# A change to a kernel

A Trainium2 kernel in raw Bass. Each change is traced through the code before it is run; then its result is given, and at the end why.

## The inputs

From the reference program:

~~~python
kernel_name = 'mk_flamingo_gated_d1_seqx_r4_070a16'
~~~

The reference program's inputs, by name, type and shape:

~~~text
x: float32 [16, 112, 256]
ctx_1024: float32 [16, 375, 256]
mask_BxS2_if0: int32 [16, 375]
g_xattn: float32 [1]
g_ffn: float32 [1]
L0_xattn_Wq: float32 [256, 256]
L0_xattn_Wk: float32 [256, 256]
L0_xattn_Wv: float32 [256, 256]
L0_xattn_Wo: float32 [256, 256]
L0_xattn_bo: float32 [256]
L0_ffn_ln_w: float32 [256]
L0_ffn_ln_b: float32 [256]
L0_ffn_router_w: float32 [256, 8]
L0_ffn_gate_w: float32 [8, 256, 512]
L0_ffn_up_w: float32 [8, 256, 512]
L0_ffn_down_w: float32 [8, 512, 256]
L0_ffn_sh_gate: float32 [256, 512]
L0_ffn_sh_up: float32 [256, 512]
L0_ffn_sh_down: float32 [512, 256]
~~~

## The kernel

This version passes the check below. Parts that the changes do not touch are left out, as marked.

~~~python
from contextlib import ExitStack
import concourse.bass as bass
from concourse import mybir
F32 = mybir.dt.float32
BF16 = mybir.dt.bfloat16
I32 = mybir.dt.int32
U32 = mybir.dt.uint32
ALU = mybir.AluOpType
ACT = mybir.ActivationFunctionType
AX = mybir.AxisListType
B, S, D = 16, 112, 256
NK = 375
H, HD = 16, 16
E, FF = 8, 512
EPS = 1e-5
P = 128
T = B * S
KC = D // P
FC = FF // P
# ... lines 20 to 31 left out
G, GB = 4, 4
GT = GB * S
# ... lines 34 to 36 left out
def build(nc, x, ctx, g_xattn, g_ffn, Wq, Wk, Wv, Wo, bo, ln_w, ln_b, router_w, gate_w, up_w, down_w,
          sh_gate, sh_up, sh_down, out):
    stack = ExitStack()
    with stack:
        def sem(name):
            return stack.enter_context(nc.semaphore(name))
        def sb(name, shape, dt=F32, scope=stack):
            return scope.enter_context(nc.sbuf_tensor(name, shape, dt))
        def bank(name, n=1):
            return stack.enter_context(nc.psum_tensor(name, [P, n * 512], F32))
        def need(eng, s, count):
            if not (isinstance(count, int) and count <= 0):
                eng.wait_ge(s, count)
# ... lines 50 to 58 left out
        ed = sb("ed", [P, E, FC, D])
        sg = sb("sg", [P, KC, FF])
        su = sb("su", [P, KC, FF])
        sd = sb("sd", [P, FC, D])
        rw = sb("rw", [P, KC, E])
        lnw = sb("lnw", [S, D])
        lnb = sb("lnb", [S, D])
# ... lines 66 to 73 left out
        rstd2 = sb("rstd2", [S, B])
# ... lines 75 to 77 left out
        lower = sb("lower", [S, S])
        ones = sb("ones", [S, P])
        iota_e = sb("iota_e", [S, E])
        iota_t = sb("iota_t", [P, TILES])
        start_t = sb("start_t", [P, TILES])
        raw = ExitStack()
# ... lines 84 to 90 stand in the diff
        kp = sb("kp", [P, 2, PARTS, NK], BF16, scope=s1)
        kr = sb("kr", [P, 2, NK], scope=s1)
        vst = [sb(f"vst{p}", [P, 3, H, VW], scope=s1) for p in range(2)]
        wkT = sb("wkT", [P, KC, D], scope=s1)
# ... lines 95 to 106 left out
        pT = [sb(f"pT{hh}", [P, 3, HQ], scope=s1) for hh in range(2)]
        turned = sb("turned", [P, NB, 32], scope=s1)
        rec = sb("rec", [P, NB], scope=s1)
        scaled = sb("scaled", [P, NB, 32], scope=s1)
# ... lines 111 to 116 stand in the diff
        silu = [sb(f"silu{p}", [P, GT], scope=s2) for p in range(2)]
        hT = sb("hT", [P, FC, GT], scope=s2)
        lgT = sb("lgT", [E, GT], scope=s2)
        lg = sb("lg", [S, GB, E], scope=s2)
        top = sb("top", [S, GB], scope=s2)
        score = sb("score", [S, GB], scope=s2)
        eq = sb("eq", [S, GB, E], scope=s2)
        pick = sb("pick", [S, GB], scope=s2)
        hot = sb("hot", [S, B, E], scope=s2)
        before = sb("before", [S, B + 1, E], scope=s2)
        tot = sb("tot", [P, E], scope=s2)
        tot_i = sb("tot_i", [P, E], I32, scope=s2)
        ntile = sb("ntile", [P, E], scope=s2)
        upto = sb("upto", [P, E], scope=s2)
        first_row = sb("first_row", [P, E], scope=s2)
        passed = sb("passed", [P, TILES * E], scope=s2)
        texp = sb("texp", [P, TILES], scope=s2)
        texp_i = sb("texp_i", [P, TILES], I32, scope=s2)
        rank = sb("rank", [S, B, E], scope=s2)
        pos = sb("pos", [S, B], scope=s2)
        pos_i = sb("pos_i", [S, B], U32, scope=s2)
        xs = [sb(f"xs{p}", [P, XROW], scope=s2) for p in range(2)]
        who = [sb(f"who{p}", [P, 1], U32, scope=s2) for p in range(2)]
        xsT = sb("xsT", [P, KC, P], scope=s2)
        gact = sb("gact", [P, FF], scope=s2)
        hrow = sb("hrow", [P, FF], scope=s2)
        hrT = sb("hrT", [P, FC, P], scope=s2)
        resid = [sb(f"resid{p}", [P, D], scope=s2) for p in range(2)]
        orow = [sb(f"orow{p}", [P, D], scope=s2) for p in range(2)]
        s2.close()
        pair = bank("pair", 2)
        single = [bank(f"single{n}") for n in range(2, 8)]
        b0, b1 = pair[:, 0:512], pair[:, 512:1024]
        b2, b3, b4, b5, b6, b7 = (s[:, :] for s in single)
# ... lines 151 to 161 left out
        st_ok = sem("st_ok")
# ... lines 163 to 183 left out
        wo_done, x2_ok = sem("wo_done"), sem("x2_ok")
# ... lines 185 to 187 left out
        xft_done, xft_a, xft_v = sem("xft_done"), sem("xft_a"), sem("xft_v")
        lgT_done, lgT_ok, lg_done = sem("lgT_done"), sem("lgT_ok"), sem("lg_done")
        rt = sem("rt")
        tanh_top, score_ok, xe_ok = sem("tanh_top"), sem("score_ok"), sem("xe_ok")
        g_done, u_done, silu_ok, h_ok = sem("g_done"), sem("u_done"), sem("silu_ok"), sem("h_ok")
        dn_done, y_ok, resid_out = sem("dn_done"), sem("y_ok"), sem("resid_out")
        rank_done, rk = sem("rank_done"), sem("rk")
# ... lines 195 to 204 left out
        def stats(ve, first, cols=slice(0, B)):
            me, mo = st[:, cols, 1], st[:, cols, 4]
            ve_, vo = st[:, cols, 2], st[:, cols, 5]
            nc.vector.tensor_tensor(mean[:, cols], me, mo, ALU.add).then_inc(lnv, 1)
            nc.vector.tensor_tensor(tmp[:, cols], me, mo, ALU.subtract).then_inc(lnv, 1)
            nc.vector.tensor_tensor(var[:, cols], ve_, vo, ALU.add).then_inc(lnv, 1)
            ve.wait_ge(lnv, first + 3)
            nc.vector.tensor_scalar(mean[:, cols], mean[:, cols], 0.5, None, ALU.mult).then_inc(lnv, 1)
            nc.vector.tensor_tensor(tmp[:, cols], tmp[:, cols], tmp[:, cols], ALU.mult).then_inc(lnv, 1)
            nc.vector.tensor_scalar(var[:, cols], var[:, cols], 1.0 / D, None, ALU.mult).then_inc(lnv, 1)
            ve.wait_ge(lnv, first + 6)
            nc.vector.scalar_tensor_tensor(out=var[:, cols], in0=tmp[:, cols], scalar=0.25, in1=var[:, cols],
                                           op0=ALU.mult, op1=ALU.add).then_inc(lnv, 1)
        STATS_STEPS = 7
        block = stack.enter_context(nc.Block())
        def exists(b):
            return not isinstance(b, int) or b < B
        @block.sync
        def _(sp):
            def load_ctx(b, p):
                src = ctx[bass.ds(b, 1)]
# ... lines 226 to 241 left out
            for dst, src in ((bo_b, bo), (lnw, ln_w), (lnb, ln_b)):
                sp.dma_start(dst[:, :], src.rearrange("(a d) -> a d", a=1).broadcast_to([S, D])).then_inc(small_in, 16)
            for n, gate in enumerate((g_xattn, g_ffn)):
                sp.dma_start(gates[:, n:n + 1], gate.rearrange("(a d) -> a d", a=1).broadcast_to([P, 1])).then_inc(small_in, 16)
            def store_keys(b, o):
                sp.wait_ge(k3_ok, 2 * b + o + 1)
                sp.dma_start(k_dram[bass.ds(b, 1), o].rearrange("a t d e k -> (d e) (a t) k"), kp[:, o, :, :])\
                    .then_inc(k_out[o], 16)
            def load_stack(b, p, hh):
                need(sp, sc_done, 6 * b - 12 + 3 * hh + 3)
                sp.wait_ge(k_out[hh], 16 * b + 16)
                src = k_dram[bass.ds(b, 1), hh]
# ... lines 254 to 258 left out
                sp.dma_start(qst[p][0:ROWS, hh * HQ:(hh + 1) * HQ].rearrange("p (e q) -> p e q", q=S),
                             q_dram[hh, :, :, :, bass.ds(b * S, S)].rearrange("t d e q -> (t d) e q"))\
# ... lines 261 to 278 left out
            for p in range(2):
                for o in range(2):
                    sp.wait_ge(q_out[p][o], 16 * NPAIR * G // 2)
            sp.wait_ge(fill_ok, 3)
            with sp.Fori(0, TILES) as t:
                sp.dma_start(xs_dram[bass.ds(t * P, P), :], zrow[:, :]).then_inc(zero_out, 16)
# ... lines 285 to 292 left out
            def expert(e):
                for dst, w in ((eu, up_w), (ed, down_w)):
                    sp.dma_start(dst[:, bass.ds(e, 1), :, :],
                                 w[bass.ds(e, 1)].rearrange("e (k p) f -> p e k f", p=P)).then_inc(exp_in, 16)
# ... lines 297 to 306 left out
            for dst, w in ((sg, sh_gate), (su, sh_up), (sd, sh_down), (rw, router_w)):
                weight(dst[:, :, :], w).then_inc(sh_in, 16)
            sp.wait_ge(x2_ok, B)
            sp.wait_ge(zero_out, 16 * TILES)
            with sp.Fori(0, E) as e:
                sp.dma_start(eg[:, bass.ds(e, 1), :, :],
                             gate_w[bass.ds(e, 1)].rearrange("e (k p) f -> p e k f", p=P)).then_inc(exp_in, 16)
            out_rows = resid_dram.rearrange("(b s) d -> s b d", s=S)
            for g in range(G):
                sp.wait_ge(y_ok, 2 * g + 2)
                sp.dma_start(out_rows[:, GB * g:GB * g + GB, :], xall[:, GB * g:GB * g + GB, :]).then_inc(resid_out, 16)
            def load_rows(t, p):
                need(sp, xst_done, t - 1)
                need(sp, who_ok, t - 1)
                sp.dma_start(xs[p][:, :], xs_dram[bass.ds(t * P, P), :]).then_inc(xs_in[p], 16)
# ... lines 322 to 329 left out
        def _(pe):
            def tr(out_, in_, n):
                return nc.tensor.transpose(out_, in_, ident[0:n, 0:n])
            pe.wait_ge(ident_ok, 1)
            def turn_weight(n, out_bank):
                for k in range(KC):
                    for o in range(KC):
                        mm = tr(out_bank[:, k * D + o * P:k * D + (o + 1) * P], wraw[:, n, o, k * P:(k + 1) * P], P)
                mm.then_inc(wT_done, 1)
            pe.wait_ge(wk_in, 16)
            turn_weight(0, b0)
            def turn_ctx(b, p, i, k):
# ... lines 342 to 344 left out
                for c, (k0, n) in enumerate(KEY_CHUNKS):
                    mm = tr((b4, b5)[k][:, k0:k0 + n], cin[p][0:n, c, k * P:(k + 1) * P], n)
                mm.then_inc(ct_done, 1)
            def project_k(b, p, o):
                pe.wait_ge(ct_a, b + 1)
                pe.wait_ge(ct_v, b + 1)
                need(pe, kr_ok, 2 * b - 2 + o + 1)
                for k in range(KC):
                    mm = nc.tensor.matmul((b4, b5)[o][:, 0:NK], wkT[:, k, o * P:(o + 1) * P], ctxT[p][:, k, 0:NK],
                                          start=(k == 0), stop=(k == KC - 1))
                mm.then_inc(kmm, 1)
            def project_v(b, p, chunks, keys):
                o = chunks[0] // 2
                need(pe, kr_ok, keys)
                for c in chunks:
                    k0, n = KEY_CHUNKS[c]
                    for k in range(KC):
                        mm = nc.tensor.matmul((b4, b5)[o][0:n, (c % 2) * D:(c % 2 + 1) * D],
                                              ctxT[p][:, k, k0:k0 + n], wvT[:, k, :],
                                              start=(k == 0), stop=(k == KC - 1))
                mm.then_inc(vmm, 1)
# ... lines 366 to 368 left out
            turn_weight(1, b1)
            pe.wait_ge(wT_ok, 1)
            for o in range(2):
                project_k(0, 0, o)
# ... lines 373 to 376 left out
            turn_weight(2, b2)
            pe.wait_ge(wox_ok, 1)
            for g in range(4):
                for o in range(KC):
# ... lines 381 to 388 stand in the diff
                    need(pe, (xt_a, xt_v)[k], g)
                    for i in range(GB):
                        mm = tr((b6, b7)[k][:, i * S:(i + 1) * S], xn[:, i, k * P:(k + 1) * P], S)
                    mm.then_inc(xt_done, 1)
            def project_q(g, o):
# ... lines 394 to 396 left out
                for k in range(KC):
                    mm = nc.tensor.matmul((b0, b1, b2, b3)[2 * (g % 2) + o][:, 0:GT], wqT[:, k, o * P:(o + 1) * P],
                                          xnT[g % 2][:, k, :], start=(k == 0), stop=(k == KC - 1))
                mm.then_inc(qmm, 1)
# ... lines 401 to 406 stand in the diff
                for o in range(2):
                    project_q(g, o)
            def max_scores(b, p, heads):
                for h in heads:
# ... lines 411 to 413 left out
                    nc.tensor.matmul((b2, b3)[h % 2][0:S, 0:NK], qst[p][0:ROWS, h * S:(h + 1) * S],
                                     kst[p][0:ROWS, h * NK:(h + 1) * NK], start=True, stop=True).then_inc(smax, 1)
            def turn_max(b, p, hh):
                pe.wait_ge(mp_ok, 2 * b + hh + 1)
                need(pe, mt_ok, 2 * b + hh)
                need(pe, x2_ok, b - 2 + hh)
                for h in range(HH):
                    hd = hh * HH + h
                    mm = nc.tensor.transpose(b7.bitcast(BF16)[ROWS:STACK, h * S:(h + 1) * S], mparts[:, hd, :],
                                             identb[0:S, 0:S])
                mm.then_inc(mt_done, 1)
            def scores(b, p, hh, c):
# ... lines 426 to 430 left out
                for h in range(HH):
                    hd = hh * HH + h
                    at = (h // 4) * 512 + (h % 4) * S
                    mm = nc.tensor.matmul(pair[:, at:at + S], kst[p][:, hd * NK + k0:hd * NK + k0 + P],
# ... lines 435 to 450 left out
            def output(b, turns):
                pe.wait_ge(att_ok, b + 1)
                pe.wait_ge(mt_ok, turns)
                for g in range(4):
                    mm = nc.tensor.matmul(b7[0:S, 0:D], att[:, g * S:(g + 1) * S], woT[:, g, :],
                                          start=(g == 0), stop=(g == 3))
                mm.then_inc(wo_done, 1)
            def batch(b, p, i, first=False):
# ... lines 459 to 469 left out
                if exists(b + 2):
                    project_k(b + 2, p, 0)
                scores(b, p, 0, 1)
                maxima(4, 5)
                if exists(b + 2):
                    project_k(b + 2, p, 1)
                scores(b, p, 0, 2)
                maxima(6, 7)
                if nxt:
                    project_v(b + 1, 1 - p, (0, 1), keys)
                scores(b, p, 1, 0)
                maxima(8, 9)
                if nxt:
                    turn_max(b + 1, 1 - p, 0)
                    project_v(b + 1, 1 - p, (2,), keys + 1)
# ... lines 485 to 492 left out
                maxima(14, 15)
                if exists(b + 3):
                    turn_ctx(b + 3, 1 - p, i + 1 + p, 1)
# ... lines 496 to 504 stand in the diff
            for k in range(KC):
                turn_ctx(2, 0, 1, k)
                max_scores(0, 0, (12 + 2 * k, 13 + 2 * k))
# ... lines 508 to 515 left out
            values(B - 1, 1, 1)
            def turn_xf(g):
                pe.wait_ge(xfb_ok, g + 1)
                need(pe, y_ok, 2 * g - 2)
# ... lines 520 to 526 stand in the diff
                pe.wait_ge(xft_v, g + 1)
                need(pe, rt, ROUTER_STEPS * (g - 1) + 1)
                for k in range(KC):
                    mm = nc.tensor.matmul(b2[0:E, 0:GT], rw[:, k, :], xfT[:, k, bass.ds(GT * g, GT)],
# ... lines 531 to 593 stand in the diff
            pe.wait_ge(v_v, B)
            pe.wait_ge(const_ok, 4)
            for g in range(G):
                group(g, last=(g == G - 1))
            def expert_of(t):
                return nc.tensor.value_load(texp_i[0:1, bass.ds(t, 1)], min_val=0, max_val=E - 1)
            def turn_rows(t, p, i):
                pe.wait_ge(xs_in[p], 16 * i + 16)
                need(pe, xst_ok, t)
                for k in range(KC):
                    mm = tr(b0[:, k * P:(k + 1) * P], xs[p][:, k * P:(k + 1) * P], P)
                mm.then_inc(xst_done, 1)
            def tile_product(w, e, out_bank, done):
                for k in range(KC):
                    mm = nc.tensor.matmul(out_bank, xsT[:, k, :], w[:, bass.ds(e, 1), k, :].rearrange("p a f -> p (a f)"),
                                          start=(k == 0), stop=(k == KC - 1))
                mm.then_inc(done, 1)
            def turn_hidden(t):
                pe.wait_ge(hrow_ok, t + 1)
                need(pe, hrt_ok, t)
                for f in range(FC):
                    mm = tr(b1[:, f * P:(f + 1) * P], hrow[:, f * P:(f + 1) * P], P)
                mm.then_inc(ht_done, 1)
            def tile_down(t, e):
                pe.wait_ge(hrt_ok, t + 1)
                need(pe, orow_ok, t)
                for f in range(FC):
                    mm = nc.tensor.matmul(b7[:, 0:D], hrT[:, f, :], ed[:, bass.ds(e, 1), f, :].rearrange("p a d -> p (a d)"),
                                          start=(f == 0), stop=(f == FC - 1))
                mm.then_inc(dt_done, 1)
            def tile(t, p, i, first=False, last=False):
# ... lines 625 to 632 left out
                if not last:
# ... lines 634 to 636 left out
            pe.wait_ge(y_ok, 2 * G)
            pe.wait_ge(rk, RANK_STEPS)
# ... lines 639 to 647 left out
            tile(TILES - 1, 0, TILES // 2, last=True)
# ... lines 649 to 651 left out
        def _(act):
# ... lines 653 to 663 left out
            put_weight(0, wkT, b0)
# ... lines 665 to 668 left out
            def first_part(b, o):
                act.wait_ge(kmm, 2 * b + o + 1)
                need(act, k_out[o], 16 * b)
                copy(kp[:, o, 0, :], (b4, b5)[o][:, 0:NK]).then_inc(k1_ok, 1)
            def second_part(b, o):
                act.wait_ge(kr_ok, 2 * b + o + 1)
                copy(kp[:, o, 1, :], kr[:, o, :]).then_inc(k2_ok, 1)
# ... lines 676 to 681 left out
            copy(wvT[:, :, :].rearrange("p k d -> p (k d)"), b1).then_inc(wT_ok, 1)
            for o in range(2):
                first_part(0, o)
            put_ctx(1, 1)
# ... lines 686 to 695 stand in the diff
                act.wait_ge(xt_done, 2 * g + 1)
                need(act, qmm, 2 * g - 2)
                copy(xnT[g % 2][:, 0, :], b6[:, 0:GT]).then_inc(xt_a, 1)
            def q_first(g, o):
                act.wait_ge(qmm, 2 * g + o + 1)
                need(act, q_out[g % 2][o], 16 * NPAIR * (g // 2))
                copy(qp[g % 2][o][:, 0, :], (b0, b1, b2, b3)[2 * (g % 2) + o][:, 0:GT]).then_inc(q1_ok, 1)
            def q_second(g, o):
# ... lines 704 to 711 stand in the diff
                q_second(g, 0)
                q_second(g, 1)
            def exps(b, hh, c):
                n = KEY_CHUNKS[c][1]
# ... lines 716 to 721 left out
            def put_max(b, p, hh):
                act.wait_ge(mt_done, 2 * b + hh + 1)
                need(act, sc_done, 6 * b - 12 + 3 * hh + 3)
                copy(qst[p][ROWS:STACK, hh * HQ:(hh + 1) * HQ], b7.bitcast(BF16)[ROWS:STACK, 0:HQ])\
                    .then_inc(mt_ok, 1)
            def batch(b, p):
# ... lines 728 to 730 left out
                if exists(b + 2):
                    first_part(b + 2, 0)
                exps(b, 0, 1)
                if exists(b + 2):
                    second_part(b + 2, 0)
                    first_part(b + 2, 1)
                exps(b, 0, 2)
                if exists(b + 2):
                    second_part(b + 2, 1)
# ... lines 740 to 751 left out
            act.wait_ge(q3_ok, 2 * G)
            for p in range(2):
                for o in range(2):
                    act.wait_ge(q_out[p][o], 16 * NPAIR * G // 2)
# ... lines 756 to 762 left out
            def put_xf(g):
                act.wait_ge(xft_done, 2 * g + 1)
                copy(xfT[:, 0, bass.ds(GT * g, GT)], b0[:, 0:GT]).then_inc(xft_a, 1)
            def silu_chunk(g, f):
                n = FC * g + f
                act.wait_ge(g_done, n + 1)
                need(act, h_ok, n - 1)
# ... lines 770 to 774 left out
            def group(g, last=False):
                silu_chunk(g, 0)
                silu_chunk(g, 1)
                if not last:
# ... lines 779 to 781 left out
                if not last:
# ... lines 783 to 785 left out
            for g in range(G):
                group(g, last=(g == G - 1))
            def put_rows(t):
                act.wait_ge(xst_done, t + 1)
                copy(xsT[:, :, :].rearrange("p k n -> p (k n)"), b0[:, 0:D]).then_inc(xst_ok, 1)
            def tile(t, last=False):
# ... lines 792 to 794 left out
                if not last:
# ... lines 796 to 800 left out
            tile(TILES - 1, last=True)
        @block.vector
        def _(ve):
# ... lines 804 to 807 left out
            def put_wo():
                ve.wait_ge(woT_done, 1)
                for n in range(2):
                    nc.vector.tensor_copy(woT[:, 2 * n:2 * n + 2, :].rearrange("p g d -> p (g d)"), (b3, b7)[n])\
                        .then_inc(woT_ok, 1)
            def spread_wo():
                ve.wait_ge(w2_in, 32)
                ve.wait_ge(fill_ok, 1)
                for o in range(KC):
                    last = nc.vector.tensor_copy(woX[:, o, :, :, 0, :],
                                                 wraw[:, 3, o, :].rearrange("p (g j d) -> p g j d", g=4, j=4))
                last.then_inc(wox_ok, 1)
# ... lines 820 to 823 left out
            def rest(b, o):
                ve.wait_ge(k1_ok, 2 * b + o + 1)
                need(ve, k3_ok, 2 * b - 1 + o)
                nc.vector.tensor_tensor(kr[:, o, :], (b4, b5)[o][:, 0:NK], kp[:, o, 0, :], ALU.subtract).then_inc(kr_ok, 1)
# ... lines 828 to 832 left out
            def statistics(b):
                nc.vector.bn_stats(st[:, bass.ds(b, 1), :].rearrange("p a n -> p (a n)"),
                                   xall[:, bass.ds(b, 1), :].rearrange("p a n -> p (a n)")).then_inc(st_ok, 1)
# ... lines 836 to 839 left out
            for o in range(2):
                rest(0, o)
            for b in range(4, 8):
                statistics(b)
            put_ctx(1, 1)
            for b in range(8, B):
                statistics(b)
# ... lines 847 to 855 stand in the diff
                    b = GB * g + i
                    nc.vector.tensor_scalar(xn[:, i, :], xall[:, b, :], mean[:, b:b + 1], rstd[:, b:b + 1],
                                            ALU.subtract, ALU.mult).then_inc(xn_ok, 1)
            def put_x(g):
                ve.wait_ge(xt_done, 2 * g + 2)
                need(ve, qmm, 2 * g - 2)
                nc.vector.tensor_copy(xnT[g % 2][:, 1, :], b7[:, 0:GT]).then_inc(xt_v, 1)
            def q_rest(g, o):
                ve.wait_ge(q1_ok, 2 * g + o + 1)
                need(ve, q3_ok, 2 * g - 1 + o)
                nc.vector.tensor_tensor(qr[o][:, :], (b0, b1, b2, b3)[2 * (g % 2) + o][:, 0:GT], qp[g % 2][o][:, 0, :],
# ... lines 867 to 877 stand in the diff
                for h in heads:
                    ve.wait_ge(smax, 16 * b + h + 1)
                    if h % HH == 0:
                        need(ve, mp_ok, 2 * b - 1 + h // HH)
                    nc.vector.tensor_reduce(negmax[:, h:h + 1], (b2, b3)[h % 2][0:S, 0:NK], AX.X, ALU.max,
                                            negate=True).then_inc(red, 1)
            def split_max(b, hh):
                own = slice(hh * HH, (hh + 1) * HH)
# ... lines 886 to 901 left out
            def add_attention(b):
                ve.wait_ge(wo_done, b + 1)
                xb = xall[:, bass.ds(b, 1), :].rearrange("p a n -> p (a n)")
                nc.vector.scalar_tensor_tensor(out=xb, in0=b7[0:S, 0:D], scalar=tanhs[0:S, 0:1], in1=xb,
                                               op0=ALU.mult, op1=ALU.add).then_inc(x2_ok, 1)
                ve.wait_ge(x2_ok, b + 1)
                nc.vector.bn_stats(st[:, bass.ds(b, 1), :].rearrange("p a n -> p (a n)"), xb).then_inc(st_ok, 1)
            def batch(b, p, first=False):
# ... lines 910 to 916 left out
                if exists(b + 2):
                    rest(b + 2, 0)
# ... lines 919 to 922 left out
                if exists(b + 2):
                    rest(b + 2, 1)
# ... lines 925 to 951 left out
            def normalise(g):
                need(ve, base_ok, g)
                for i in range(GB):
# ... lines 955 to 964 stand in the diff
                if b == B - GB + 1:
                    ve.wait_ge(st_ok, 2 * B - GB)
                    stats(ve, STATS_STEPS, slice(0, B - GB))
                if b == B - 2:
# ... lines 969 to 974 stand in the diff
                nc.vector.tensor_copy(xfT[:, 1, bass.ds(GT * g, GT)], b1[:, 0:GT]).then_inc(xft_v, 1)
            def put_logits(g):
                ve.wait_ge(lgT_done, g + 1)
                nc.vector.tensor_copy(lgT[:, :], b2[0:E, 0:GT]).then_inc(lgT_ok, 1)
            def router(g):
                n = ROUTER_STEPS * g
                ve.wait_ge(lg_done, g + 1)
                nc.vector.tensor_copy(lg[:, :, :].rearrange("p b e -> p (b e)"), b2[0:S, GT:GT + GB * E]).then_inc(rt, 1)
# ... lines 983 to 985 left out
                nc.vector.tensor_tensor(eq[:, :, :], lg[:, :, :], top[:, :, None].broadcast_to([S, GB, E]), ALU.is_equal)\
                    .then_inc(rt, 1)
                ve.wait_ge(rt, n + 3)
                nc.vector.scalar_tensor_tensor(out=eq[:, :, :], in0=eq[:, :, :], scalar=-float(E),
                                               in1=iota_e[:, None, :].broadcast_to([S, GB, E]),
                                               op0=ALU.mult, op1=ALU.add).then_inc(rt, 1)
# ... lines 992 to 994 left out
                nc.vector.scalar_tensor_tensor(out=hot[:, bass.ds(GB * g, GB), :],
                                               in0=iota_e[:, None, :].broadcast_to([S, GB, E]), scalar=-float(E),
                                               in1=pick[:, :, None].broadcast_to([S, GB, E]),
                                               op0=ALU.add, op1=ALU.is_equal).then_inc(rt, 1)
                for i in range(GB):
                    ve.wait_ge(rt, n + 6 + i)
                    b = GB * g + i
                    nc.vector.tensor_tensor(before[:, bass.ds(b + 1, 1), :], before[:, bass.ds(b, 1), :],
                                            hot[:, bass.ds(b, 1), :], ALU.add).then_inc(rt, 1)
                ve.wait_ge(tanh_top, g + 1)
                nc.vector.tensor_scalar(score[:, :], score[:, :], 0.5, 0.5, ALU.mult, ALU.add).then_inc(score_ok, 1)
# ... lines 1006 to 1012 stand in the diff
                ve.wait_ge(silu_ok, n + 1)
                ve.wait_ge(u_done, n + 1)
                if f == 0:
                    need(ve, dn_done, 2 * g)
                nc.vector.tensor_tensor(hT[:, f, :], silu[f % 2][:, :], (b4, b6)[f % 2][:, 0:GT], ALU.mult).then_inc(h_ok, 1)
            def add_shared(g, j):
                ve.wait_ge(dn_done, 2 * g + j + 1)
                if j == 0:
                    ve.wait_ge(base_ok, g + 1)
                xb = xall[:, GB * g + 2 * j:GB * g + 2 * j + 2, :]
                nc.vector.scalar_tensor_tensor(out=xb, in0=(b7, b0)[j][0:S, :].rearrange("p (a n) -> p a n", a=2),
# ... lines 1024 to 1030 stand in the diff
                                        start_t[:, None, :].broadcast_to([P, E, TILES]), ALU.is_gt).then_inc(rk, 1)
                ve.wait_ge(rk, 2)
                nc.vector.tensor_reduce(ntile[:, :], by_expert, AX.X, ALU.add).then_inc(rk, 1)
                ve.wait_ge(rk, 3)
                nc.vector.tensor_copy(upto[:, 0:1], ntile[:, 0:1]).then_inc(rk, 1)
                for e in range(1, E):
                    ve.wait_ge(rk, 3 + e)
                    nc.vector.tensor_tensor(upto[:, e:e + 1], upto[:, e - 1:e], ntile[:, e:e + 1], ALU.add).then_inc(rk, 1)
                ve.wait_ge(rk, 11)
                nc.vector.tensor_tensor(first_row[:, :], upto[:, :], ntile[:, :], ALU.subtract).then_inc(rk, 1)
                by_tile = passed[:, :].rearrange("p (t e) -> p t e", e=E)
                nc.vector.tensor_tensor(by_tile, iota_t[:, :, None].broadcast_to([P, TILES, E]),
# ... lines 1043 to 1049 stand in the diff
                nc.vector.tensor_reduce(texp[:, :], by_tile, AX.X, ALU.add).then_inc(rk, 1)
                ve.wait_ge(rk, 16)
                nc.vector.tensor_reduce(pos[:, :], rank[:, :, :], AX.X, ALU.add).then_inc(rk, 1)
                nc.vector.tensor_scalar(texp_i[:, :], texp[:, :], float(E - 1), None, ALU.min).then_inc(rk, 1)
                ve.wait_ge(rk, 17)
# ... lines 1055 to 1073 stand in the diff
                hidden(g, 2)
                if g + 1 < G:
                    put_logits(g + 1)
                hidden(g, 3)
# ... lines 1078 to 1087 stand in the diff
                ve.wait_ge(ut_done, t + 1)
                need(ve, ht_done, t)
                nc.vector.tensor_tensor(hrow[:, :], gact[:, :], b4, ALU.mult).then_inc(hrow_ok, 1)
            def put_hidden(t):
                ve.wait_ge(ht_done, t + 1)
                need(ve, dt_done, t)
                nc.vector.tensor_copy(hrT[:, :, :].rearrange("p f n -> p (f n)"), b1).then_inc(hrt_ok, 1)
            def finish_rows(t, p, i):
# ... lines 1096 to 1098 left out
                nc.vector.scalar_tensor_tensor(out=orow[p][:, :], in0=b7[:, 0:D], scalar=tanhs[:, 1:2], in1=resid[p][:, :],
                                               op0=ALU.mult, op1=ALU.add).then_inc(orow_ok, 1)
# ... lines 1101 to 1113 left out
        def _(pool):
            nc.gpsimd.memset(ident[:, :], 0.0).then_inc(ident_z, 1)
            pool.wait_ge(ident_z, 1)
            nc.gpsimd.affine_select(out=ident[:, :], in_=ident[:, :], compare_op=ALU.not_equal, fill=1.0, base=0,
# ... lines 1118 to 1122 left out
            nc.gpsimd.memset(ones[:, :], 1.0).then_inc(fill_ok, 1)
            pool.wait_ge(fill_ok, 5)
            nc.gpsimd.affine_select(out=lower[:, :], in_=ones[:, 0:S], compare_op=ALU.is_gt, fill=0.0, base=0,
                                    pattern=[[1, S]], channel_multiplier=-1).then_inc(const_ok, 1)
            for dst, first, step, n in ((iota_e, E, 1, E), (iota_t, 0, 1, TILES), (start_t, 0, P, TILES)):
                nc.gpsimd.iota(dst[:, :], pattern=[[step, n]], base=first, channel_multiplier=0,
# ... lines 1129 to 1131 left out
                need(pool, ones_k, 2 * p)
                nc.gpsimd.memset(kst[p][ROWS:STACK, :], 1.0).then_inc(ones_k, 1)
                nc.gpsimd.memset(kst[p][0:ROWS, H * NK:H * NK + 16], 0.0).then_inc(ones_k, 1)
            pool.wait_ge(ones_k, 4)
            def third_part(b, o):
                pool.wait_ge(k2_ok, 2 * b + o + 1)
                nc.gpsimd.tensor_tensor(kp[:, o, 2, :], kr[:, o, :], kp[:, o, 1, :], ALU.subtract).then_inc(k3_ok, 1)
            for b in range(2):
                for o in range(2):
                    third_part(b, o)
            pool.wait_ge(lnv, STATS_STEPS)
            pool.wait_ge(fill_ok, 4)
            nc.gpsimd.tensor_scalar(tmp[:, :], var[:, :], EPS, 1.0, ALU.add, ALU.mult).then_inc(rs_ok, 1)
            pool.wait_ge(rs_ok, 1)
            nc.gpsimd.tensor_tensor(rstd[:, :], tmp[:, :], mhalf[:, :], ALU.pow).then_inc(rs_ok, 1)
            for g in range(G):
                for o in range(2):
                    pool.wait_ge(q2_ok, 2 * g + o + 1)
                    nc.gpsimd.tensor_tensor(qp[g % 2][o][:, 2, :], qr[o][:, :], qp[g % 2][o][:, 1, :], ALU.subtract)\
                        .then_inc(q3_ok, 1)
            pool.wait_ge(ones_k, 4)
            pool.wait_ge(tanh_ok, 1)
            nc.gpsimd.tensor_scalar(bo_b[:, :], bo_b[:, :], tanhs[0:S, 0:1], 0.0, ALU.mult, ALU.add).then_inc(tb_ok, 1)
            pool.wait_ge(tb_ok, 1)
            pool.wait_ge(xn_ok, B)
            nc.gpsimd.tensor_tensor(xall[:, :, :], xall[:, :, :], bo_b[:, None, :].broadcast_to([S, B, D]),
                                    ALU.add).then_inc(xb_ok, 1)
            def rsqrt(first, cols):
# ... lines 1160 to 1162 left out
                def plus_eps(src):
                    nc.gpsimd.tensor_scalar(tmp[:, cols], src[:, cols], EPS, 1.0, ALU.add, ALU.mult).then_inc(rs_ok, 1)
                pool.wait_ge(lnv, STATS_STEPS * (2 + (first - 2) // 6))
                plus_eps(var)
                step(first + 1, rstd, tmp, mhalf, ALU.pow)
                step(first + 2, tmp, var, rstd, ALU.mult)
                step(first + 3, tmp, tmp, rstd, ALU.mult)
                pool.wait_ge(rs_ok, first + 4)
                plus_eps(tmp)
# ... lines 1172 to 1178 stand in the diff
                    .then_inc(xn2_scaled, 1)
                pool.wait_ge(xn2_scaled, g + 1)
                xg = xall[:, GB * g:GB * g + GB, :]
                nc.gpsimd.tensor_tensor(xg, xg, xn2[:, :, :], ALU.add).then_inc(base_ok, 1)
            def scale_out(b):
                pool.wait_ge(rec_ok, b + 1)
                need(pool, att_ok, b)
                nc.gpsimd.tensor_tensor(scaled[:, :, :], turned[:, :, :], rec[:, :, None].broadcast_to([P, NB, 32]),
                                        ALU.mult).then_inc(scaled_ok, 1)
            def batch(b):
                if exists(b + 2):
                    third_part(b + 2, 0)
                scale_out(b - 1)
                if exists(b + 2):
                    third_part(b + 2, 1)
            for o in range(2):
                third_part(2, o)
            batch(1)
            with pool.Fori(2, B - 2) as b:
                batch(b)
            batch(B - 2)
            rsqrt(2, slice(0, B - GB))
            shift(0)
# ... lines 1202 to 1213 stand in the diff
            pool.wait_ge(xe_ok, B)
            pool.wait_ge(s2_fill, 3)
            for b in range(B):
                nc.gpsimd.indirect_dma_start(out=xs_dram[:, :], out_offset=bass.IndirectOffsetOnAxis(ap=pos_i[:, b:b + 1], axis=0),
                                             in_=xe[:, b, :], in_offset=None).then_inc(scat, 16)
            def fetch(t):
# ... lines 1220 to 1225 left out
                nc.gpsimd.indirect_dma_start(out=resid[p][:, :], out_offset=None, in_=resid_dram[:, :],
                                             in_offset=bass.IndirectOffsetOnAxis(ap=who[p][:, 0:1], axis=0),
                                             bounds_check=T - 1, oob_is_err=False).then_inc(resid_in[p], 16)
            def store(t):
                p = t % 2
                pool.wait_ge(orow_ok, t + 1)
                nc.gpsimd.indirect_dma_start(out=out.rearrange("b s d -> (b s) d"),
                                             out_offset=bass.IndirectOffsetOnAxis(ap=who[p][:, 0:1], axis=0),
                                             in_=orow[p][:, :], in_offset=None,
                                             bounds_check=T - 1, oob_is_err=False).then_inc(out_done[p], 16)
            pool.wait_ge(resid_out, 16 * G)
# ... lines 1237 to 1262 left out
~~~

## The check

Each version is built for the chip and then run in the instruction-level simulator with its race detector on. The run must end, and the outputs must be finite and agree with the reference within bounds. A version can fail by a data race, a semaphore race, a deadlock, NaN or inf, wrong values, a read of memory that it has not written, or a refusal by the build. The simulator fills memory that was never written with NaN and refuses most reads of bytes that still belong to an earlier tile. The race detector takes semaphore waits and drains, with what follows from them, as order. Queue order serves between TensorE's matmuls and transposes, except in the row-tile case below; on another engine it does not order a compute instruction's write after an earlier compute instruction's read, whatever the distance. It also counts as data races, when nothing orders them, two engines on one PSUM bank and 32-partition quadrant, reads included; two matmuls from different row tiles of one tiling mode into one bank and quadrant; and two Pool instructions in which different Q7 cores both read or both write the same 16 partitions, the cores being counted from each operand's start partition. A wait on an engine's compute instruction covers its earlier compute instructions. Most reads of SBUF or PSUM bytes last written under another tensor's name are refused, padding included.

## Change 1, to the kernel above

~~~diff
--- before.py
+++ after.py
@@ -84,7 +84,7 @@
         wraw = sb("wraw", [P, 4, KC, D], scope=raw)
         raw.close()
         xn2 = sb("xn2", [S, GB, D])
-        xf = sb("xf", [S, GB, D])
+        xf0 = sb("xf0", [S, GB, D])
         s1 = ExitStack()
         cin = [sb(f"cin{p}", [P, 3, D], scope=s1) for p in range(2)]
         ctxT = [sb(f"ctxT{p}", [P, KC, NK + 1], scope=s1) for p in range(2)]
@@ -111,6 +111,7 @@
         att = sb("att", [P, 4 * S], scope=s1)
         s1.close()
         s2 = ExitStack()
+        xf = [xf0, sb("xf1", [S, GB, D], scope=s2)]
         eg = sb("eg", [P, E, KC, FF], scope=s2)
         xfT = sb("xfT", [P, KC, T], scope=s2)
         xe = sb("xe", [S, B, XROW], scope=s2)
@@ -381,8 +382,6 @@
                     mm = tr((b3, b7)[g // 2][:, (g % 2) * D + o * P:(g % 2) * D + (o + 1) * P],
                             woX[:, o, g].rearrange("p j two d -> p (j two d)"), P)
             mm.then_inc(woT_done, 1)
-            for o in range(2):
-                project_k(1, 1, o)
             def turn_x(g):
                 pe.wait_ge(xn_ok, GB * (g + 1))
                 for k in range(KC):
@@ -401,6 +400,8 @@
             pe.wait_ge(wT_ok, 3)
             pe.wait_ge(woT_ok, 2)
             turn_x(0)
+            for o in range(2):
+                project_k(1, 1, o)
             for g in range(G):
                 if g + 1 < G:
                     turn_x(g + 1)
@@ -496,9 +497,9 @@
                 values(b, p, 0)
             pe.wait_ge(ones_k, 4)
             pe.wait_ge(turn_base, 1)
+            project_v(0, 0, (0, 1), 3)
             pe.wait_ge(qr_ok, 2 * G)
             max_scores(0, 0, (0, 1, 2, 3))
-            project_v(0, 0, (0, 1), 3)
             max_scores(0, 0, (4, 5, 6, 7))
             project_v(0, 0, (2,), 4)
             max_scores(0, 0, (8, 9, 10, 11))
@@ -520,7 +521,7 @@
                 for k in range(KC):
                     need(pe, (xft_a, xft_v)[k], g)
                     for i in range(GB):
-                        mm = tr((b0, b1)[k][:, i * S:(i + 1) * S], xf[:, i, k * P:(k + 1) * P], S)
+                        mm = tr((b0, b1)[k][:, i * S:(i + 1) * S], xf[g % 2][:, i, k * P:(k + 1) * P], S)
                     mm.then_inc(xft_done, 1)
             def router_logits(g):
                 pe.wait_ge(xft_a, g + 1)
@@ -531,63 +532,59 @@
                                           start=(k == 0), stop=(k == KC - 1))
                 mm.then_inc(lgT_done, 1)
             def turn_logits(g):
+                pe.wait_ge(lgT_ok, g + 1)
                 for i in range(GB):
                     mm = tr(b2[0:S, GT + i * E:GT + (i + 1) * E], lgT[:, i * S:(i + 1) * S], E)
                 mm.then_inc(lg_done, 1)
-            def gate_up(g, f, last=False):
+            def gate_up(g, f):
                 n = FC * g + f
                 for w, banks, free, done in ((sg, (b3, b5), silu_ok, g_done), (su, (b4, b6), h_ok, u_done)):
                     need(pe, free, n - 1)
-                    if f == FC - 1 and w is su and not last:
-                        pe.wait_ge(lgT_ok, g + 2)
                     for k in range(KC):
                         mm = nc.tensor.matmul(banks[f % 2][:, 0:GT], w[:, k, f * P:(f + 1) * P],
                                               xfT[:, k, bass.ds(GT * g, GT)], start=(k == 0), stop=(k == KC - 1))
                     mm.then_inc(done, 1)
-            def down(g, last=False):
-                pe.wait_ge(h_ok, FC * g + FC)
-                for j in range(2):
-                    need(pe, y_ok, 2 * g - 1 + j)
-                    if j == 0 and last:
-                        pe.wait_ge(rk, 14)
-                    if j == 0 and isinstance(g, int) and g == 0:
-                        pe.wait_ge(x2_ok, B)
-                    for i in range(2):
-                        for f in range(FC):
-                            at = (2 * j + i) * S
-                            mm = nc.tensor.matmul((b7, b0)[j][0:S, i * D:(i + 1) * D], hT[:, f, at:at + S], sd[:, f, :],
-                                                  start=(f == 0), stop=(f == FC - 1))
-                    mm.then_inc(dn_done, 1)
+            def down(g, j):
+                need(pe, y_ok, 2 * g - 1 + j)
+                if g == 0 and j == 0:
+                    pe.wait_ge(x2_ok, B)
+                for i in range(2):
+                    for f in range(FC):
+                        if j == 0 and i == 0:
+                            pe.wait_ge(h_ok, FC * g + f + 1)
+                        at = (2 * j + i) * S
+                        mm = nc.tensor.matmul((b7, b0)[j][0:S, i * D:(i + 1) * D], hT[:, f, at:at + S], sd[:, f, :],
+                                              start=(f == 0), stop=(f == FC - 1))
+                mm.then_inc(dn_done, 1)
             def ranks():
                 pe.wait_ge(rt, ROUTER_STEPS * G)
-                pe.wait_ge(y_ok, 2 * (G - 1) - 1)
-                nc.tensor.matmul(b7[0:S, 0:B * E], lower[:, :], hot[:, :, :].rearrange("p b e -> p (b e)"),
+                nc.tensor.matmul(b2[0:S, 0:B * E], lower[:, :], hot[:, :, :].rearrange("p b e -> p (b e)"),
                                  start=True, stop=False)
-                nc.tensor.matmul(b7[0:S, 0:B * E], ones[:, 0:S], before[:, 0:B, :].rearrange("p b e -> p (b e)"),
+                nc.tensor.matmul(b2[0:S, 0:B * E], ones[:, 0:S], before[:, 0:B, :].rearrange("p b e -> p (b e)"),
                                  start=False, stop=True)
-                nc.tensor.matmul(b7[:, B * E:(B + 1) * E], ones[:, :], before[:, B, :], start=True, stop=True)\
+                nc.tensor.matmul(b2[:, B * E:(B + 1) * E], ones[:, :], before[:, B, :], start=True, stop=True)\
                     .then_inc(rank_done, 1)
             def group(g, last=False):
                 gate_up(g, 0)
-                if last:
-                    ranks()
                 gate_up(g, 1)
                 if not last:
                     turn_xf(g + 1)
                 gate_up(g, 2)
                 if not last:
                     router_logits(g + 1)
-                gate_up(g, 3, last)
+                gate_up(g, 3)
                 if not last:
                     turn_logits(g + 1)
-                down(g, last)
+                down(g, 0)
+                if g == G - 2:
+                    ranks()
+                down(g, 1)
             pe.wait_ge(exp_ok, 6 * B)
             pe.wait_ge(red, H * B)
             turn_xf(0)
             pe.wait_ge(sh_in, 64)
             router_logits(0)
             output(B - 1, 2 * B)
-            pe.wait_ge(lgT_ok, 1)
             turn_logits(0)
             pe.wait_ge(turned_ok, B)
             pe.wait_ge(v_a, B)
@@ -686,10 +683,6 @@
             for o in range(2):
                 second_part(0, o)
             put_weight(2, wqT, b2)
-            for o in range(2):
-                first_part(1, o)
-            for o in range(2):
-                second_part(1, o)
             act.wait_ge(small_in, 80)
             nc.scalar.activation(tanhs[:, :], gates[:, :], ACT.Tanh).then_inc(tanh_ok, 1)
             def put_x(g):
@@ -704,8 +697,13 @@
                 act.wait_ge(qr_ok, 2 * g + o + 1)
                 copy(qp[g % 2][o][:, 1, :], qr[o][:, :]).then_inc(q2_ok, 1)
             put_x(0)
+            for o in range(2):
+                first_part(1, o)
+            put_x(1)
+            for o in range(2):
+                second_part(1, o)
             for g in range(G):
-                if g + 1 < G:
+                if 0 < g < G - 1:
                     put_x(g + 1)
                 q_first(g, 0)
                 q_first(g, 1)
@@ -847,9 +845,6 @@
             ve.wait_ge(st_ok, B)
             stats(ve, 0)
             spread_wo()
-            for o in range(2):
-                rest(1, o)
-            put_wo()
             def norm_x(g):
                 need(ve, xt_done, 2 * g)
                 for i in range(GB):
@@ -867,11 +862,16 @@
                                         ALU.subtract).then_inc(qr_ok, 1)
             ve.wait_ge(rs_ok, 2)
             norm_x(0)
+            put_wo()
             put_x(0)
+            norm_x(1)
+            for o in range(2):
+                rest(1, o)
             for g in range(G):
                 if g + 1 < G:
-                    norm_x(g + 1)
                     put_x(g + 1)
+                if g + 2 < G:
+                    norm_x(g + 2)
                 for o in range(2):
                     q_rest(g, o)
             def maxima(b, heads):
@@ -955,10 +955,12 @@
                     b = GB * g + i
                     nc.vector.tensor_scalar(xn2[:, i, :], xall[:, b, :], mean[:, b:b + 1], rstd[:, b:b + 1],
                                             ALU.subtract, ALU.mult).then_inc(xn2_ok, 1)
-                need(ve, xft_done, 2 * g)
+            def normalise_again(g):
+                need(ve, xft_done, 2 * g - 2)
                 for i in range(GB):
                     ve.wait_ge(xn2_ok, GB * g + i + 1)
-                    nc.vector.scalar_tensor_tensor(out=xf[:, i, :], in0=xn2[:, i, :], scalar=rstd2[:, GB * g + i:GB * g + i + 1],
+                    nc.vector.scalar_tensor_tensor(out=xf[g % 2][:, i, :], in0=xn2[:, i, :],
+                                                   scalar=rstd2[:, GB * g + i:GB * g + i + 1],
                                                    in1=lnw[:, :], op0=ALU.mult, op1=ALU.mult).then_inc(xf_ok, 1)
             for b in range(B - 4, B):
                 batch(b, b % 2)
@@ -969,6 +971,7 @@
                     ve.wait_ge(rs_ok, 8)
                     ve.wait_ge(small_in, 80)
                     normalise(0)
+                    normalise_again(0)
             turn_out(B - 1)
             def put_xf(g):
                 ve.wait_ge(xft_done, 2 * g + 2)
@@ -1006,7 +1009,7 @@
                 ve.wait_ge(score_ok, g + 1)
                 ve.wait_ge(xfb_ok, g + 1)
                 for i in range(GB):
-                    nc.vector.tensor_scalar(xe[:, bass.ds(GB * g + i, 1), 0:D].rearrange("p a n -> p (a n)"), xf[:, i, :],
+                    nc.vector.tensor_scalar(xe[:, bass.ds(GB * g + i, 1), 0:D].rearrange("p a n -> p (a n)"), xf[g % 2][:, i, :],
                                             score[:, i:i + 1], None, ALU.mult).then_inc(xe_ok, 1)
             def hidden(g, f):
                 n = FC * g + f
@@ -1024,7 +1027,7 @@
                                                scalar=tanhs[0:S, 1:2], in1=xb, op0=ALU.mult, op1=ALU.add).then_inc(y_ok, 1)
             def tiles_and_places():
                 ve.wait_ge(rank_done, 1)
-                nc.vector.tensor_copy(tot[:, :], b7[:, B * E:(B + 1) * E]).then_inc(rk, 1)
+                nc.vector.tensor_copy(tot[:, :], b2[:, B * E:(B + 1) * E]).then_inc(rk, 1)
                 ve.wait_ge(rk, 1)
                 by_expert = passed[:, :].rearrange("p (e t) -> p e t", e=E)
                 nc.vector.tensor_tensor(by_expert, tot[:, :, None].broadcast_to([P, E, TILES]),
@@ -1043,7 +1046,7 @@
                                         upto[:, None, :].broadcast_to([P, TILES, E]), ALU.is_ge).then_inc(rk, 1)
                 ve.wait_ge(rk, 12)
                 nc.vector.scalar_tensor_tensor(out=rank[:, :, :], in0=first_row[0:S, None, :].broadcast_to([S, B, E]),
-                                               scalar=float(P), in1=b7[0:S, 0:B * E].rearrange("p (b e) -> p b e", e=E),
+                                               scalar=float(P), in1=b2[0:S, 0:B * E].rearrange("p (b e) -> p b e", e=E),
                                                op0=ALU.mult, op1=ALU.add).then_inc(rk, 1)
                 ve.wait_ge(rk, 14)
                 nc.vector.tensor_tensor(rank[:, :, :], rank[:, :, :], hot[:, :, :], ALU.mult).then_inc(rk, 1)
@@ -1055,19 +1058,19 @@
                 nc.vector.tensor_copy(pos_i[:, :], pos[:, :]).then_inc(rk, 1)
             put_xf(0)
             turn_back(B - 1)
+            normalise(1)
             put_logits(0)
+            normalise_again(1)
             add_attention(B - 1)
             nc.vector.memset(before[:, 0, :], 0.0).then_inc(s2_init, 1)
-            ve.wait_ge(st_ok, 2 * B)
-            stats(ve, 2 * STATS_STEPS, slice(B - GB, B))
             ve.wait_ge(const_ok, 4)
             ve.wait_ge(s2_init, 1)
             router(0)
-            normalise(1)
             for g in range(G):
                 hidden(g, 0)
-                if g == G - 1:
-                    tiles_and_places()
+                if g == 0:
+                    ve.wait_ge(st_ok, 2 * B)
+                    stats(ve, 2 * STATS_STEPS, slice(B - GB, B))
                 hidden(g, 1)
                 if g + 1 < G:
                     put_xf(g + 1)
@@ -1078,10 +1081,13 @@
                 if g + 1 < G:
                     router(g + 1)
                 add_shared(g, 0)
+                if g + 2 == G:
+                    tiles_and_places()
                 if g + 2 == G - 1:
                     ve.wait_ge(rs_ok, 14)
                 if g + 2 < G:
                     normalise(g + 2)
+                    normalise_again(g + 2)
                 add_shared(g, 1)
             def hidden_rows(t):
                 ve.wait_ge(gact_ok, t + 1)
@@ -1172,7 +1178,7 @@
                 step(first + 5, rstd2, tmp, mhalf, ALU.pow)
             def shift(g):
                 pool.wait_ge(xf_ok, GB * g + GB)
-                nc.gpsimd.tensor_tensor(xf[:, :, :], xf[:, :, :], lnb[:, None, :].broadcast_to([S, GB, D]), ALU.add)\
+                nc.gpsimd.tensor_tensor(xf[g % 2][:, :, :], xf[g % 2][:, :, :], lnb[:, None, :].broadcast_to([S, GB, D]), ALU.add)\
                     .then_inc(xfb_ok, 1)
             def base(g):
                 nc.gpsimd.tensor_scalar(xn2[:, :, :], xn2[:, :, :], tanhs[0:S, 1:2], 0.0, ALU.mult, ALU.add)\
@@ -1202,12 +1208,13 @@
             batch(B - 1)
             base(0)
             scale_out(B - 1)
+            shift(1)
+            base(1)
             rsqrt(8, slice(B - GB, B))
-            pool.wait_ge(x2_ok, B)
             nc.gpsimd.iota(xe[:, :, D].bitcast(I32), pattern=[[S, B]], base=0, channel_multiplier=1).then_inc(s2_fill, 1)
             for p in range(2):
                 nc.gpsimd.memset(resid[p][:, :], 0.0).then_inc(s2_fill, 1)
-            for g in range(1, G):
+            for g in range(2, G):
                 shift(g)
                 base(g)
             pool.wait_ge(rk, RANK_STEPS)
~~~

### Trace

1. The hunks, in the diff's order.
 - `xf` becomes `xf0`, placed beside `xn2` where `wraw` stood. `xf1`, 4*256*4 = 4096 bytes, becomes the first tensor of scope `s2`.
 - PE: `project_k(1, 1, o)` (b4, b5, `kmm`) moves from before the definition of `turn_x` to after `turn_x(0)`.
 - PE: `project_v(0, 0, (0, 1), 3)` (b4) moves ahead of the `qr_ok` wait.
 - PE: `turn_xf` reads `xf[g % 2]`. The `lgT_ok` wait moves into `turn_logits`. `down` is split by j. `ranks` moves from b7 to b2 and to group G-2.
 - ACT: `first_part(1, o)` and `second_part(1, o)` move after `put_x(0)`. `put_x(1)` stands between them, and the loop condition becomes `0 < g < G - 1`.
 - Vector: `rest(1, o)` moves after `norm_x(1)`, and `put_wo()` moves after `norm_x(0)`. The loop runs `norm_x` two ahead.
 - Vector: `normalise` is split and `normalise_again` writes `xf[g % 2]`. `xe` reads it. `tiles_and_places` reads b2 and runs in group 2. The last `stats` moves into group 0.
 - Pool: `shift` uses `xf[g % 2]`. `shift(1)` and `base(1)` come before `rsqrt(8, ...)`. The wait on `x2_ok` is removed and the loop starts at 2.

2. Storage of `xf1`. Several tensors of scope `s1` are in left-out lines, so no total can be formed. `xf1` starts where the first tensors of `s1` stood, that is `cin` (2*3072 bytes). Its first writer is `normalise_again(1)`, after `turn_back(B - 1)`, and by then the contexts have long been transposed and loaded. The rest of `s2` moves up 4096 bytes. `eg` is loaded after `sp.wait_ge(x2_ok, B)`. The overlap of `xfT` with `s1` tensors depends on left-out declarations and is not decided here.

3. PE start-up. `turn_x(0)` waits `xn_ok` >= 4. Its preceding waits are `wT_ok` >= 3 and `woT_ok` >= 2. Then `project_k(1, 1, 0)` waits `ct_a` and `ct_v` >= 2 and `kr_ok` >= 1, and o=1 waits `kr_ok` >= 2. Both `kr_ok` counts come from `rest(0, o)`. So `project_k(1, 1, o)` now executes only once `xn_ok` has reached 4.

4. ACT start-up. After `put_weight(2, wqT, b2)` and the tanh, `put_x(0)` waits `xt_done` >= 1, which is PE's `turn_x(0)`. Next `first_part(1, 0)` waits `kmm` >= 3, `put_x(1)` waits `xt_done` >= 3, and then `second_part(1, 0)` waits `kr_ok` >= 3 and raises `k2_ok` to 3. Hence `k2_ok` = 3 requires `xt_done` >= 1, and so `xn_ok` >= 4.

5. Vector start-up. After `stats(ve, 0)` and `spread_wo()` comes `ve.wait_ge(rs_ok, 2)`, then `norm_x(0)`, which raises `xn_ok` from 0 to 4. Then come `put_wo()`, `put_x(0)`, `norm_x(1)` and only then `rest(1, o)`, which raises `kr_ok` to 3 and 4. Hence `xn_ok` = 4 needs `rs_ok` = 2, and `kr_ok` = 3 needs it too.

6. Who raises `rs_ok` to 2, and after what? Pool's printed text, which the diff leaves alone, is `for b in range(2): for o in range(2): third_part(b, o)`, then `pool.wait_ge(lnv, STATS_STEPS)`, then the two instructions that raise `rs_ok`. `third_part(b, o)` starts with `pool.wait_ge(k2_ok, 2 * b + o + 1)`:
 - b=0, o=0: `k2_ok` >= 1, from `second_part(0, 0)`, met.
 - b=0, o=1: `k2_ok` >= 2, met.
 - b=1, o=0: `k2_ok` >= 3, from `second_part(1, 0)` only.
 A wait on Pool stops everything later in Pool's stream, so `rs_ok` stays 0 until `k2_ok` reaches 3.

7. Does some other path break the ring? Pool waits for `k2_ok` 3. ACT reaches `second_part(1, 0)` only after `put_x(0)`, which waits for `xt_done` 1. PE gives that in `turn_x(0)` after `xn_ok` 4. Vector gives that in `norm_x(0)` after `rs_ok` 2. Pool gives that after `k2_ok` 3. The later `rsqrt(2, ...)` and `rsqrt(8, ...)` also run on Pool, behind the same loop. `rest(1, 0)` is a second closing arm, since it also stands behind `ve.wait_ge(rs_ok, 2)`.

8. The same ring in the old order, as a test of the reading. Before the change PE issued `project_k(1, 1, o)` before `turn_x(0)`. ACT ran `first_part(1, o)` and `second_part(1, o)` before `put_x(0)`, and Vector ran `rest(1, o)` before `ve.wait_ge(rs_ok, 2)`. So `k2_ok` reached 4 with no need of `rs_ok`. The three moves remove exactly that independence, and Pool's order was not moved with them. The ring is therefore real and independent of timing.

9. The Q loop's counts. Vector does `put_x(1)` at g=0 and `norm_x(2)` after it with `xt_done` >= 4. ACT does `put_x(2)` at g=1 and `put_x(3)` at g=2. Together with the early `put_x(0)` and `put_x(1)` each group is copied once, so the counts agree.

10. Early `project_v`. Keys = 3 means `kr_ok` >= 3, so `rest(1, 0)` has finished with b4, and ACT's `first_part(1, 0)` read precedes it through `k1_ok`. The bank is free.

11. `ranks` on b2. It waits `rt` at ROUTER_STEPS * G, which covers `router(3)`'s read of b2. `router(3)` runs in Vector's g=2 trip before `add_shared(2, 0)`, and PE issued `turn_logits(3)` before `down(2, 0)`. `tiles_and_places` follows in the same trip on `rank_done`. No ring is seen here, and b2 has no later matmul in group 3.

12. Double-buffered `xf`. `normalise_again(2)` writes `xf0` after `need(ve, xft_done, 2)`, and its `xn2_ok` waits come behind `router(0)`'s reads on Vector, which they cover. `shift(0)`'s writes were awaited through `xfb_ok`. `base(1)` scales `xn2` after `shift(1)` has waited `xf_ok` >= 8. These close.

13. The removed Pool wait on `x2_ok`. `rsqrt(8, ...)` waits `lnv` >= 7 * (2 + 1) = 21, and that third `stats` follows `ve.wait_ge(st_ok, 2 * B)`, which follows the last attention add. The `iota` into `xe` is still ordered.

14. Weighing. The step 6 and 7 ring is met at start-up, before the first rstd exists, and holds on every schedule. The only open point elsewhere is `xfT`'s shifted overlap, and execution never gets that far. The forecast is a deadlock: Pool in `third_part(1, 0)`, ACT in `put_x(0)`, PE in `turn_x(0)` or on the `woT_ok` wait just before it, and Vector at `rs_ok` 2.

Verdict before the run: it deadlocks (chance of passing: 2 in 100).

### Result

The version deadlocked.

~~~text
DeadlockException: Deadlock detected!
simulate(): machine quiescent with 19 timeline(s) still parked — deadlock:
  core 0 I-3229: parked on SemWait { wait: SyncWait { sync_type: semaphore, id: 123, ant_name: Some("xt_done"), wait_mode: sem_ge_imm, wait_value: Some(1), wait_reg: None }, receive_overhead_ns: 8 }
  core 0 I-3776: parked on SemWait { wait: SyncWait { sync_type: semaphore, id: 121, ant_name: Some("rs_ok"), wait_mode: sem_ge_imm, wait_value: Some(2), wait_reg: None }, receive_overhead_ns: 7 }
  core 0 I-4924: parked on SemWait { wait: SyncWait { sync_type: semaphore, id: 147, ant_name: Some("k2_ok"), wait_mode: sem_ge_imm, wait_value: Some(3), wait_reg: None }, receive_overhead_ns: 35 }
[cut]
~~~

## Trying a fix

Step 6 found this, and step 7 its ring: `rs_ok` 2 is Vector's wait, `k2_ok` 3 is Pool's in `third_part(1, 0)`, and `xt_done` 1 is ACT's in `put_x(0)`. Pool must raise `rs_ok` to 2 before `third_part(1, o)`; the remaining message is cut.

~~~diff
--- before.py
+++ after.py
@@ -1143,7 +1143,6 @@
                 pool.wait_ge(k2_ok, 2 * b + o + 1)
                 nc.gpsimd.tensor_tensor(kp[:, o, 2, :], kr[:, o, :], kp[:, o, 1, :], ALU.subtract).then_inc(k3_ok, 1)
-            for b in range(2):
-                for o in range(2):
-                    third_part(b, o)
+            for o in range(2):
+                third_part(0, o)
             pool.wait_ge(lnv, STATS_STEPS)
             pool.wait_ge(fill_ok, 4)
@@ -1151,4 +1150,6 @@
             pool.wait_ge(rs_ok, 1)
             nc.gpsimd.tensor_tensor(rstd[:, :], tmp[:, :], mhalf[:, :], ALU.pow).then_inc(rs_ok, 1)
+            for o in range(2):
+                third_part(1, o)
             for g in range(G):
                 for o in range(2):
~~~

Pool now needs only `k2_ok` 2 and `lnv` 7 before `rs_ok` 2, so `norm_x(0)`, `turn_x(0)` and both `rest(1, o)` can follow. `third_part(1, o)` still precedes every third part of Q, and all counts stay. The remaining risks are an order in the left-out SP lines, and a race hidden so far where the shifted `s2` tensors, `xfT` above all, overlap `s1`. A pass is likely. Chance of passing: 83 in 100.

The patched version passed the check.

The run confirms that the ring is gone and that no second fault lay behind it on the checked run; the patched version was not run on a chip. The patch cures the fault, gives up no part of the change and adds no wait. The forecast's "Pool now needs only `k2_ok` 2 and `lnv` 7" is false: Pool also waits for `fill_ok` 4, and for `rs_ok` 1 between its two rstd instructions.

## Why change 1 failed

Each engine meets the waits of its own stream in order, so a ring of waits that each stand before the increment the next one needs holds on every schedule. The rule comes from the code. Before change 1, batch 1's key work on PE, ACT and Vector stood before anything that needed `rs_ok`, and this protected Pool's order. The Trainium skill's page "Debugging Trainium Hangs" lists unsatisfiable semaphore waits as a cause of hangs, so a chip would hang too (not run).

The trace in hindsight. The forecast of a deadlock was right. Step 6 decided it by following `rs_ok` back to Pool's unchanged loop, and step 7 closed the ring; both hold. Step 14 left PE's place open between `turn_x(0)` and the `woT_ok` wait. Since `put_wo()` stands behind `norm_x(0)`, the code puts PE at `woT_ok` >= 2, though the cut message does not show it. Step 2 rested on left-out declarations for the shifted `s2` layout. The patched version keeps that layout, so its pass settles the doubt for the simulator, as it does for the moves of steps 9 to 13, taken together.

To carry over. When work is moved behind a wait on one engine, list every other engine's in-order stream that waits for that work, and check that none of them must pass it before producing what the new wait needs, including streams the diff leaves alone.
